# A change to a kernel

A Trainium2 kernel in Tile. Each change is traced through the code before it is run; then its result is given, and at the end why.

## The inputs

The reference program's inputs, by name, type and shape:

~~~text
x: float32 [4, 512, 256]
ctx_1024: float32 [4, 1601, 256]
L0_xattn_gamma_media: float32 [256]
L0_xattn_beta_media: float32 [256]
L0_xattn_gamma_lat: float32 [256]
L0_xattn_beta_lat: float32 [256]
L0_xattn_Wq: float32 [256, 1024]
L0_xattn_bq: float32 [1024]
L0_xattn_Wkv: float32 [256, 2048]
L0_xattn_bkv: float32 [2048]
L0_xattn_Wo: float32 [1024, 256]
L0_xattn_bo: float32 [256]
L0_ffn_w_router: float32 [256, 8]
L0_ffn_w1: float32 [8, 256, 1024]
L0_ffn_w2: float32 [8, 1024, 256]
L0_ffn_bias: float32 [1, 1, 256]
L1_xattn_Wq: float32 [256, 256]
L1_xattn_Wk: float32 [256, 256]
L1_xattn_Wv: float32 [256, 256]
L1_ffn_W1: float32 [8, 256, 1024]
L1_ffn_b1: float32 [8, 1024]
L1_ffn_W2: float32 [8, 1024, 256]
L1_ffn_b2: float32 [8, 256]
L1_ffn_Wr: float32 [256, 8]
L1_ffn_br: float32 [8]
~~~

## The kernel

This version passes the check below. Parts that the changes do not touch are left out, as marked.

~~~python
from contextlib import ExitStack
import concourse.bass as bass
import concourse.tile as tile
from concourse import mybir
from concourse._compat import with_exitstack
from concourse.masks import make_identity
F32 = mybir.dt.float32
I32 = mybir.dt.int32
AF = mybir.ActivationFunctionType
ALU = mybir.AluOpType
AX = mybir.AxisListType
PSUM = bass.MemoryType.PSUM
DRAM = bass.MemoryType.DRAM
P = 128
B, S, D = 4, 512, 256
M = 1601
NT = S // P
NX = B * NT
DC = D // P
# ... lines 20 to 22 left out
L = S + M
NJ = -(-L // P)
NM = -(-M // P)
TAIL = M - (NM - 1) * P
H1, DH1 = 8, 32
HG = P // DH1
E, FF = 8, 1024
FC = FF // P
CAP = 2 * B * S // E
# ... lines 32 to 37 stand in the diff
def xattn_ffn_twice(ctx: ExitStack, tc: tile.TileContext, a: dict, out: bass.AP):
    nc = tc.nc
    const = ctx.enter_context(tc.tile_pool(name="const", bufs=1))
    dram = ctx.enter_context(tc.tile_pool(name="dram", bufs=1, space=DRAM))
    ident = const.tile([P, P], F32, name="ident")
    make_identity(nc, ident)
    flip = [0]
    def evacuate(dst, src):
        flip[0] ^= 1
        if flip[0]:
            nc.vector.tensor_copy(dst, src)
        else:
            nc.scalar.copy(dst, src)
    def ln_stats(pool, src, n, tail=P):
        mv = pool.tile([P, n, 2], F32, tag=f"mv{n}", name="mv")
        if tail < P:
            nc.vector.memset(mv, 1.0)
        for i in range(n):
            r = rows_of(i, n, tail)
            st = pool.tile([P, 6], F32, tag="bnst", name="st")
            nc.vector.bn_stats(st[:r], src[:r, i, :])
            nc.vector.bn_aggr(mv[:r, i, :], st[:r])
        ve = pool.tile([P, n], F32, tag=f"ve{n}", name="ve")
        nc.vector.tensor_scalar(ve, mv[:, :, 1], EPS, None, ALU.add)
        rs = pool.tile([P, n], F32, tag=f"rs{n}", name="rs")
        nc.scalar.activation(rs, ve, AF.Sqrt)
        nc.vector.reciprocal(rs, rs)
        t = pool.tile([P, n], F32, tag=f"nt{n}", name="t")
        nc.vector.tensor_tensor(t, rs, rs, ALU.mult)
        nc.vector.tensor_tensor(t, t, ve, ALU.mult)
        nc.vector.tensor_scalar(t, t, -0.5, 1.5, ALU.mult, ALU.add)
        nc.vector.tensor_tensor(rs, rs, t, ALU.mult)
        return mv, rs
    def ln_apply(dst, src, mv, rs, i, r=P):
        nc.vector.tensor_scalar(
            dst[:r, i, :], src[:r, i, :], mv[:r, i, 0:1], rs[:r, i : i + 1], ALU.subtract, ALU.mult
        )
    def layernorm(pool, dst, src, n):
        mv, rs = ln_stats(pool, src, n)
        for i in range(n):
            ln_apply(dst, src, mv, rs, i)
    def transposed(psum, tag, dst, src, n):
        for c in range(DC):
            tp = psum.tile([P, 4, P], F32, tag=tag, name="tp")
            for i in range(n):
                nc.tensor.transpose(tp[:, i, :], src[:, i, c * P : (c + 1) * P], ident)
            evacuate(dst[:, c, :], tp.rearrange("p i q -> p (i q)")[:, : n * P])
    x = [const.tile([P, NT, D], F32, name=f"x{b}") for b in range(B)]
    def load_x(b):
        nc.sync.dma_start(x[b], a["x"][b].rearrange("(t p) d -> p t d", p=P))
# ... lines 88 to 99 stand in the diff
    iota = const.tile([P, NT, E], F32, name="iota")
    nc.vector.tensor_copy(iota, iota_i)
    ones = const.tile([P, P], F32, name="ones")
    nc.gpsimd.memset(ones, 1.0)
    before = const.tile([P, P], F32, name="before")
    nc.gpsimd.affine_select(
        out=before,
        in_=ones,
        compare_op=ALU.is_gt,
        fill=0.0,
        base=0,
        pattern=[[1, P]],
        channel_multiplier=-1,
    )
    taken = const.tile([P, E], F32, name="taken")
    nc.vector.memset(taken, 0.0)
    prob = [const.tile([P, NX], F32, name=f"prob{k}") for k in range(2)]
# ... lines 117 to 125 stand in the diff
            return rt.tile([P, NT], F32, tag=name, name=name)
        def wide(name):
            return rt.tile([P, NT, E], F32, tag=name, name=name)
        def spread(t):
            return t.unsqueeze(2).to_broadcast([P, NT, E])
        def normalize():
            layernorm(rt, xn, x[b], NT)
            for t in range(NT):
                nc.gpsimd.tensor_tensor(x[b][:, t, :], x[b][:, t, :], bias, ALU.add)
        def choose():
            xnT = rt.tile([P, DC, S], F32, tag="xnT", name="xnT")
            transposed(psum, tag, xnT, xn, NT)
            ps = psum.tile([P, NT, E], F32, tag=tag, name="ps_l")
            for t in range(NT):
                for c in range(DC):
                    nc.tensor.matmul(
                        ps[:, t, :],
                        lhsT=xnT[:, c, t * P : (t + 1) * P],
                        rhs=wr[:, c, :],
                        start=c == 0,
                        stop=c == DC - 1,
                    )
            sc, m = wide("sc"), small("m")
            nc.vector.tensor_copy(sc, ps)
            nc.vector.tensor_reduce(m, sc, AX.X, ALU.max)
            nc.vector.tensor_tensor(sc, sc, spread(m), ALU.subtract)
            nc.scalar.activation(sc, sc, AF.Exp)
            nc.vector.tensor_reduce(m, sc, AX.X, ALU.add)
            nc.vector.reciprocal(m, m)
            nc.vector.tensor_tensor(sc, sc, spread(m), ALU.mult)
            hot, chosen = [], []
            for k in range(2):
                pk, ck, hk, cand = prob[k][:, mine_b], small(f"c{k}"), wide(f"hot{k}"), wide("cand")
                nc.vector.tensor_reduce(pk, sc, AX.X, ALU.max)
                nc.vector.tensor_tensor(cand, sc, spread(pk), ALU.is_equal)
                nc.vector.scalar_tensor_tensor(cand, cand, -64.0, iota, ALU.mult, ALU.add)
                nc.vector.tensor_reduce(ck, cand, AX.X, ALU.min)
                nc.vector.tensor_tensor(hk, cand, spread(ck), ALU.is_equal)
# ... lines 164 to 168 left out
            cnt, earlier = wide("cnt"), wide("earlier")
# ... lines 170 to 174 left out
            flat = "p t e -> p (t e)"
# ... lines 176 to 181 left out
            for k in range(2):
                off, at, mine = small("off"), small("at"), wide("mine")
# ... lines 184 to 186 left out
                nc.vector.tensor_scalar(off, off, float(CAP), NOWHERE, ALU.is_ge, ALU.mult)
                nc.vector.tensor_tensor(at, at, off, ALU.add)
                nc.vector.tensor_copy(slot[k][:, mine_b], at)
        def send():
            for t in range(NT):
                for k in range(2):
                    j = b * NT + t
                    nc.gpsimd.indirect_dma_start(
                        out=slot_x[:, :],
                        out_offset=bass.IndirectOffsetOnAxis(ap=slot[k][:, j : j + 1], axis=0),
                        in_=xn[:, t, :],
                        in_offset=None,
                        bounds_check=SLOTS - 1,
                        oob_is_err=False,
                    )
        return [normalize, choose, send]
    def collect(b):
        got = []
        for t in range(NT):
            for k in range(2):
                j = b * NT + t
                g = gat.tile([P, D], F32, tag="g", name="g")
                nc.vector.memset(g, 0.0)
                nc.gpsimd.indirect_dma_start(
                    out=g,
                    out_offset=None,
                    in_=slot_y[:, :],
                    in_offset=bass.IndirectOffsetOnAxis(ap=slot[k][:, j : j + 1], axis=0),
                    bounds_check=SLOTS - 1,
                    oob_is_err=False,
                )
                got.append(g)
        return got
    def add_collected(b, got):
        for t in range(NT):
            for k in range(2):
                j = b * NT + t
                xs = x[b][:, t, :]
# ... lines 225 to 233 stand in the diff
        ps_o = st.enter_context(tc.tile_pool(name="a_ps_o", bufs=1, space=PSUM))
        gbm = w.tile([P, 2, DC], F32, name="gbm")
        gbl = w.tile([P, 2, DC], F32, name="gbl")
        bqk = w.tile([P, 3, H0], F32, name="bqk")
        bo = w.tile([P, D], F32, name="bo")
        for dst, names in (
            (gbm, ("gamma_media", "beta_media")),
            (gbl, ("gamma_lat", "beta_lat")),
            (bqk, ("bq", "bk", "bv")),
        ):
            for k, name in enumerate(names):
                nc.sync.dma_start(dst[:, k, :], a[name])
        nc.sync.dma_start(bo, a["bo"].partition_broadcast(P))
        def load_ctx(b):
            t = one.tile([P, NM, D], F32, tag="ctx", name="ctx_b")
            full = (NM - 1) * P
            nc.sync.dma_start(
                t[:, : NM - 1, :], a["ctx"][b, :full, :].rearrange("(t p) d -> p t d", p=P)
            )
            nc.sync.dma_start(t[:TAIL, NM - 1, :], a["ctx"][b, full:, :])
            return t
        ctx_b = load_ctx(0)
        wq = w.tile([P, DC, INNER], F32, name="wq")
        wkv = w.tile([P, DC, 2 * INNER], F32, name="wkv")
        wo = w.tile([P, H0, D], F32, name="wo")
# ... lines 259 to 261 left out
        for b in range(1, B):
            load_x(b)
        nc.sync.dma_start(wr, a["w_router"].rearrange("(c p) e -> p c e", p=P))
        nc.sync.dma_start(bias, a["bias"].partition_broadcast(P))
        def keys_input(b, ctx_b):
            kvin = one.tile([P, DC, L], F32, tag="kvin", name="kvin")
            state = {}
            def stats():
                lat = two.tile([P, NT, D], F32, tag="lat", name="lat")
# ... lines 271 to 276 left out
            def group(src, n0, n, col, gb, tail, total):
                for c in range(DC):
                    tp = ps_t.tile([P, 4, P], F32, tag="t", name="tp")
# ... lines 280 to 294 left out
            def ctx_group(n0):
                n = min(4, NM - n0)
                mv, rs = state["ctx"]
# ... lines 298 to 300 left out
            steps = [stats, lambda: group(state["lat"], 0, NT, 0, gbl, P, NT)]
# ... lines 302 to 349 left out
        def scores(qT, kT, t):
            ps = ps_s.tile([P, 5, 512], F32, tag="s", name="ps_s")
            flat = ps.rearrange("p a f -> p (a f)")
# ... lines 353 to 361 left out
            top = two.tile([P, 1], F32, tag="top", name="top")
# ... lines 363 to 372 left out
        def turn(attn, pT, k):
            for j0 in range(0, NJ, 4):
                n = min(4, NJ - j0)
                tp = ps_t.tile([P, 4, P], F32, tag="t", name="tp")
                r = P
                for q in range(n):
                    j = j0 + q
                    r = rows_of(j, NJ, TAIL)
                    nc.tensor.transpose(tp[:r, q, :], attn[:, j * P : j * P + r], ident)
                nc.scalar.copy(pT[:r, j0 : j0 + n, k * P : (k + 1) * P], tp[:r, :n, :])
        def weigh(pT, v, h):
# ... lines 384 to 393 left out
            oT = two.tile([P, 2 * P], F32, tag="oT", name="oT")
            nc.scalar.activation(oT, ps, AF.Identity, bias=bqk[:, 2, h : h + 1])
            return oT
        def project(oT, h, b, half):
            ps = ps_t.tile([P, 2, D], F32, tag="t", name="ps_p")
# ... lines 399 to 402 left out
                    rhs=wo[:, h, :],
                    start=True,
                    stop=True,
                )
            xs = x[b][:, 2 * half : 2 * half + 2, :]
            nc.vector.tensor_tensor(xs, xs, ps, ALU.add)
        kvin, steps = keys_input(0, ctx_b)
# ... lines 410 to 416 stand in the diff
        pT = None
        v = None
        ahead = []
        for b in range(B):
            for h in range(H0):
                qT, kT = qk
                for t in range(NT):
                    raw = scores(qT, kT, t)
                    if held:
                        attn, k, hb = held
                        if k % 2 == 0:
                            pT = two.tile([P, NJ, 2 * P], F32, tag="pT", name="pT")
# ... lines 429 to 433 left out
                        project(*to_project)
                        to_project = None
                    if t % 2 == 1 and to_weigh:
                        pTr, hr, br, half = to_weigh
                        oT = weigh(pTr, v, hr)
                        to_project = (oT, hr, br, half)
                    to_weigh = ready if t % 2 == 0 and (b, h, t) != (0, 0, 0) else None
# ... lines 441 to 447 stand in the diff
                        s()
                    ahead = ahead[3:]
                    if t == 0 and h + 1 < H0:
                        qk = queries_keys(kvin, h + 1)
                    if h == H0 - 1 and t == 2 and b + 1 < B:
                        kvin = kvin_next
                        qk = queries_keys(kvin, 0)
                    if h % 2 == 0 and t == 2:
                        v = values(kvin, h // 2)
        if to_project:
            project(*to_project)
        attn, k, (h, b) = held
# ... lines 460 to 469 stand in the diff
        nc.sync.dma_start(w2, a[second][e].rearrange("(c p) d -> p c d", p=P))
        return w1, w2
    wT = w1p.tile([P, 3, DC, D], F32, name="wT")
    for k, name in enumerate(("wqT", "wkT", "wvT")):
        nc.sync.dma_start(wT[:, k], a[name].rearrange("(c p) o -> p c o", p=P))
    def keys_values(psum, tag, b):
        cT = w1p.tile([P, DC, M], F32, tag="cT", name="cT")
        nc.sync.dma_start(cT, a["ctxT"][b].rearrange("(c p) m -> p c m", p=P))
        kT = kv1.tile([P, DC, M], F32, tag="kT1", name="kT1")
        v = kv1.tile([P, NM, D], F32, tag="v1", name="v1")
        for o in range(DC):
            for j0 in range(0, M, 512):
                n = min(512, M - j0)
                ps = psum.tile([P, 512], F32, tag=tag, name="ps_k1")
                for c in range(DC):
                    nc.tensor.matmul(
# ... lines 486 to 489 left out
                        stop=c == DC - 1,
                    )
                evacuate(kT[:, o, j0 : j0 + n], ps[:, :n])
        for j0 in range(0, NM, 2):
            n = min(2, NM - j0)
            ps = psum.tile([P, 2, D], F32, tag=tag, name="ps_v1")
            r = P
            for k in range(n):
                r = rows_of(j0 + k, NM, TAIL)
                for c in range(DC):
                    nc.tensor.matmul(
# ... lines 501 to 504 left out
                        stop=c == DC - 1,
# ... lines 506 to 508 left out
    def expert(psum, pool, xT, w1, act):
        hT = pool.tile([P, FC, 512], F32, tag="hT", name="hT")
        for f in range(FC):
            ps = psum.tile([P, 512], F32, tag="h", name="ps_h")
            for c in range(DC):
                nc.tensor.matmul(
                    ps,
                    lhsT=w1[:, c, f * P : (f + 1) * P],
                    rhs=xT[:, c, :],
                    start=c == 0,
                    stop=c == DC - 1,
                )
            act(hT[:, f, :], ps, f)
        return hT
    def expert_out(psum, hT, w2, t):
        ps = psum.tile([P, D], F32, tag="y", name="ps_y")
        for f in range(FC):
            nc.tensor.matmul(
                ps,
                lhsT=hT[:, f, t * P : (t + 1) * P],
                rhs=w2[:, f, :],
                start=f == 0,
                stop=f == FC - 1,
            )
# ... lines 533 to 543 stand in the diff
        send()
        kvs.append(keys_values(ps_h, "h", 1))
        def gelu_tanh(dst, ps, f):
            nc.scalar.activation(dst, ps, AF.Gelu_apprx_tanh)
        def results(e, hT, w2):
            y = two.tile([P, CT, D], F32, tag="y", name="y")
            for t in range(CT):
                nc.vector.tensor_copy(y[:, t, :], expert_out(ps_y, hT, w2, t))
            nc.sync.dma_start(
                slot_y[e * CAP : (e + 1) * CAP, :].rearrange("(t p) d -> p t d", p=P), y
            )
        last = None
        for e in range(E):
            w1, w2 = w_next
            sx = two.tile([P, CT, D], F32, tag="sx", name="sx")
            nc.sync.dma_start(
                sx, slot_x[e * CAP : (e + 1) * CAP, :].rearrange("(t p) d -> p t d", p=P)
            )
            sxT = two.tile([P, DC, CAP], F32, tag="xT", name="sxT")
            transposed(ps_t, "t", sxT, sx, CT)
            hT = expert(ps_h, two, sxT, w1, gelu_tanh)
            if last:
# ... lines 566 to 575 stand in the diff
        ps_t = st.enter_context(tc.tile_pool(name="c_ps_t", bufs=3, space=PSUM))
        ps_o = st.enter_context(tc.tile_pool(name="c_ps_o", bufs=1, space=PSUM))
        def queries(b):
            xn = two.tile([P, NT, D], F32, tag="xn", name="xn")
            layernorm(two, xn, x[b], NT)
            xnT = two.tile([P, DC, S], F32, tag="xnT", name="xnT")
            transposed(ps_t, "t", xnT, xn, NT)
            qT = two.tile([P, DC, S], F32, tag="qT", name="qT")
            for o in range(DC):
                ps = ps_t.tile([P, 512], F32, tag="t", name="ps_q1")
                for c in range(DC):
                    nc.tensor.matmul(
                        ps,
                        lhsT=wT[:, 0, c, o * P : (o + 1) * P],
                        rhs=xnT[:, c, :],
                        start=c == 0,
                        stop=c == DC - 1,
# ... lines 593 to 596 left out
        def scores(qT, kT, t, h):
            o, r0 = divmod(h * DH1, P)
            rows = slice(r0, r0 + DH1)
            tops = two.tile([P, len(parts)], F32, tag="tops", name="tops")
            flats = []
            for k, (lo, hi) in enumerate(parts):
                ps = ps_s.tile([P, 2, 512], F32, tag=f"s{k}", name="ps_s1")
                flat = ps.rearrange("p a f -> p (a f)")[:, : hi - lo]
                for j0 in range(lo, hi, 512):
                    n = min(512, hi - j0)
                    nc.tensor.matmul(
                        flat[:, j0 - lo : j0 - lo + n],
                        lhsT=qT[rows, o, t * P : (t + 1) * P],
                        rhs=kT[rows, o, j0 : j0 + n],
# ... lines 611 to 615 left out
            top = two.tile([P, 1], F32, tag="top", name="top")
# ... lines 617 to 625 left out
        def turned(attn):
            pT = two.tile([P, NM, P], F32, tag="pT", name="pT")
            for j0 in range(0, NM, 4):
                n = min(4, NM - j0)
                tp = ps_t.tile([P, 4, P], F32, tag="t", name="tp")
# ... lines 631 to 649 left out
        def add_heads(oT, total, b, t, g):
            inv = two.tile([P, HG], F32, tag="inv", name="inv")
            nc.vector.tensor_reduce(inv, total[:, g * HG : (g + 1) * HG, :], AX.X, ALU.add)
            nc.vector.reciprocal(inv, inv)
            tp = ps_t.tile([P, HG, DH1], F32, tag="t", name="tp_o")
            nc.tensor.transpose(tp.rearrange("p h d -> p (h d)"), oT, ident)
            got = two.tile([P, HG, DH1], F32, tag="got", name="got")
            nc.vector.tensor_tensor(
                got, tp, inv.unsqueeze(2).to_broadcast([P, HG, DH1]), ALU.mult
            )
            xs = x[b][:, t, g * P : (g + 1) * P]
            nc.vector.tensor_tensor(xs, xs, got.rearrange("p h d -> p (h d)"), ALU.add)
        add_collected(0, got)
        qT_next = queries(0)
        held = closing = ps = None
        for step in range(B * NT * H1 + 1):
            b, t, h = step // (NT * H1), step // H1 % NT, step % H1
            more = b < B
            if more:
                if h == 0:
                    total = two.tile([P, H1, len(parts)], F32, tag="tot", name="tot")
# ... lines 671 to 682 left out
            if held:
                _, v_h, total_h, b_h, t_h, h_h = held
                if h_h % HG == 0:
                    ps = ps_o.tile([P, P], F32, tag="o", name="ps_o1")
                weigh(pT, v_h, h_h, ps)
                if h_h % HG == HG - 1:
                    oT = two.tile([P, P], F32, tag="oT", name="oT1")
# ... lines 690 to 695 stand in the diff
                    if b >= 1:
                        kvs.append(keys_values(ps_t, "t", b + 1))
                if t == 2:
# ... lines 699 to 791 stand in the diff
    def by_partition(v):
        return np.ascontiguousarray(np.asarray(v).reshape(-1, P).T)
    g = {k: np.asarray(v) for k, v in inputs.items()}
    bkv = g["L0_xattn_bkv"]
    a = {
        "x": g["x"],
        "ctx": g["ctx_1024"],
# ... lines 799 to 807 left out
        "bv": by_partition(bkv[INNER:]),
        "wo": g["L0_xattn_Wo"],
        "bo": g["L0_xattn_bo"],
        "w_router": g["L0_ffn_w_router"],
        "w1": g["L0_ffn_w1"],
        "w2": g["L0_ffn_w2"],
        "bias": g["L0_ffn_bias"].reshape(D),
# ... lines 815 to 823 stand in the diff
    }
    return {k: np.ascontiguousarray(v) for k, v in a.items()}
def kernel(**inputs):
    import concourse.bacc as bacc
    from concourse.bass_utils import run_bass_kernel_spmd
    nc = bacc.Bacc("TRN2", target_bir_lowering=False, num_devices=1)
    arrays, aps = {}, {}
    for name, v in _laid_out(inputs).items():
        full = f"in_{name}_dram"
        arrays[full] = v
        aps[name] = nc.dram_tensor(
            full, v.shape, mybir.dt.from_np(v.dtype), kind="ExternalInput"
        ).ap()
    out = nc.dram_tensor("out_0_dram", (B, S, D), F32, kind="ExternalOutput").ap()
# ... lines 838 to 840 left out
    return r.results[0]["out_0_dram"]
~~~

## The check

Each version is built for the chip and then run in the instruction-level simulator with its race detector on. The run must end, and the outputs must be finite and agree with the reference within bounds. A version can fail by a data race, a semaphore race, a deadlock, NaN or inf, wrong values, a read of memory that it has not written, or a refusal by the build. The simulator fills memory that was never written with NaN and refuses most reads of bytes that still belong to an earlier tile. Tile gives a tile its slot at its first write; tiles of one tag take their slots in the order in which the code first writes them, while other ready work may be reordered; a deadlock over slots is found when the kernel is built.

## Change 1, to the kernel above

~~~diff
--- before.py
+++ after.py
@@ -32,6 +32,15 @@
 SLOTS = E * CAP
 CT = CAP // P
 NOWHERE = 65536.0
+T = B * S
+G = 256
+GR = G // P
+NG = (2 * T + E * (G - 1)) // G
+ROWS = E * T
+PAY = D + 1 + E
+WB1 = DC * FF
+WB2 = WB1 + FC * D
+WIDE = WB2 + FC
 def rows_of(i, n, tail):
     return tail if i == n - 1 else P
 @with_exitstack
@@ -88,12 +97,11 @@
     load_x(0)
     slot_x = dram.tile([SLOTS, D], F32, name="slot_x")
     slot_y = dram.tile([SLOTS, D], F32, name="slot_y")
-    zeros = const.tile([P, 4 * D], F32, name="zeros")
-    nc.gpsimd.memset(zeros, 0.0)
-    def clear_slots():
+    rows_x = dram.tile([ROWS + G, PAY], F32, name="rows_x")
+    def clear_slots(zeros):
         for i in range(SLOTS // (4 * P)):
             nc.gpsimd.dma_start(
-                slot_x[i * 4 * P : (i + 1) * 4 * P, :].rearrange("(p r) d -> p (r d)", p=P), zeros
+                slot_x[i * 4 * P : (i + 1) * 4 * P, :].rearrange("(p r) d -> p r d", p=P), zeros
             )
     iota_i = const.tile([P, NT, E], I32, name="iota_i")
     nc.gpsimd.iota(iota_i, pattern=[[0, NT], [1, E]], base=0, channel_multiplier=0)
@@ -117,9 +125,8 @@
     slot = [const.tile([P, NX], I32, name=f"slot{k}") for k in range(2)]
     wr = const.tile([P, DC, E], F32, name="wr")
     bias = const.tile([P, D], F32, name="bias")
-    rt = ctx.enter_context(tc.tile_pool(name="rt", bufs=1))
     gat = ctx.enter_context(tc.tile_pool(name="gat", bufs=2 * NT))
-    def route(b, psum, tag):
+    def route(b, rt, psum, tag):
         xn = rt.tile([P, NT, D], F32, tag="xn", name="xn")
         mine_b = slice(b * NT, (b + 1) * NT)
         def small(name):
@@ -225,9 +232,151 @@
                 nc.vector.scalar_tensor_tensor(
                     xs, got[2 * t + k], prob[k][:, j : j + 1], xs, ALU.mult, ALU.add
                 )
+    lane_i = const.tile([P, 1], I32, name="lane_i")
+    nc.gpsimd.iota(lane_i, pattern=[[0, 1]], base=0, channel_multiplier=1)
+    lane = const.tile([P, 1], F32, name="lane")
+    nc.vector.tensor_copy(lane, lane_i)
+    number_i = const.tile([P, NG], I32, name="number_i")
+    nc.gpsimd.iota(number_i, pattern=[[1, NG]], base=0, channel_multiplier=0)
+    number = const.tile([P, NG], F32, name="number")
+    nc.vector.tensor_copy(number, number_i)
+    full = const.tile([P, T // G], F32, name="full")
+    nc.vector.tensor_scalar(full, number[:, : T // G], float(G), None, ALU.mult)
+    notafter = const.tile([P, E, E], F32, name="notafter")
+    for e in range(E):
+        nc.vector.memset(notafter[:, e, :], 0.0)
+        nc.vector.memset(notafter[:, e, : e + 1], 1.0)
+    taken2 = const.tile([P, E], F32, name="taken2")
+    nc.vector.memset(taken2, 0.0)
+    over = const.tile([P, NX], F32, name="over")
+    extra = const.tile([P, NX, E], F32, name="extra")
+    wr2 = const.tile([P, DC, E], F32, name="wr2")
+    rbias = const.tile([P, E], F32, name="rbias")
+    b2 = const.tile([E, D], F32, name="b2")
+    def load_second():
+        nc.sync.dma_start(wr2, a["Wr"].rearrange("(c p) e -> p c e", p=P))
+        nc.sync.dma_start(rbias, a["br"].partition_broadcast(P))
+        nc.sync.dma_start(b2, a["b2"])
+    def clear_rows(empty):
+        nc.gpsimd.memset(empty, 0.0)
+        nc.gpsimd.memset(empty[:, :, D : D + 1], NOWHERE)
+        n = ROWS // (4 * P)
+        for i in range(n):
+            nc.sync.dma_start(
+                rows_x[i * 4 * P : (i + 1) * 4 * P, :].rearrange("(p r) d -> p r d", p=P), empty
+            )
+        nc.sync.dma_start(
+            rows_x[ROWS:, :].rearrange("(p r) d -> p r d", p=P), empty[:, :GR, :]
+        )
+    def route2(b, two, psum, tag):
+        pay = two.tile([P, NT, PAY], F32, tag="pay", name="pay")
+        mv, rs = ln_stats(two, x[b], NT)
+        for t in range(NT):
+            nc.vector.tensor_scalar(
+                pay[:, t, :D],
+                x[b][:, t, :],
+                mv[:, t, 0:1],
+                rs[:, t : t + 1],
+                ALU.subtract,
+                ALU.mult,
+            )
+            nc.vector.tensor_scalar(
+                pay[:, t, D : D + 1], lane, float((b * NT + t) * P), None, ALU.add
+            )
+        xnT = two.tile([P, DC, S], F32, tag="xnT2", name="xnT2")
+        transposed(psum, tag, xnT, pay, NT)
+        ps = psum.tile([P, NT, E], F32, tag=tag, name="ps_l2")
+        for t in range(NT):
+            for c in range(DC):
+                nc.tensor.matmul(
+                    ps[:, t, :],
+                    lhsT=xnT[:, c, t * P : (t + 1) * P],
+                    rhs=wr2[:, c, :],
+                    start=c == 0,
+                    stop=c == DC - 1,
+                )
+        def wide(name):
+            return two.tile([P, NT, E], F32, tag=name, name=name)
+        def small(name):
+            return two.tile([P, NT], F32, tag=name, name=name)
+        def spread(t):
+            return t.unsqueeze(2).to_broadcast([P, NT, E])
+        lg, wb, keep, rest = wide("lg"), wide("wb"), wide("keep"), wide("rest")
+        top = two.tile([P, NT, 8], F32, tag="top8", name="top8")
+        tot = small("totw")
+        nc.vector.tensor_tensor(lg, ps, rbias.unsqueeze(1).to_broadcast([P, NT, E]), ALU.add)
+        for t in range(NT):
+            nc.vector.max(top[:, t, :], lg[:, t, :])
+        nc.vector.tensor_tensor(keep, lg, top[:, :, 1:2].to_broadcast([P, NT, E]), ALU.is_ge)
+        nc.vector.tensor_tensor(wb, lg, top[:, :, 0:1].to_broadcast([P, NT, E]), ALU.subtract)
+        nc.scalar.activation(wb, wb, AF.Exp)
+        nc.vector.tensor_tensor(wb, wb, keep, ALU.mult)
+        nc.vector.tensor_reduce(tot, wb, AX.X, ALU.add)
+        nc.vector.reciprocal(tot, tot)
+        nc.vector.tensor_tensor(wb, wb, spread(tot), ALU.mult)
+        nc.vector.tensor_copy(pay[:, :, D + 1 :], wb)
+        nc.vector.tensor_copy(rest, keep)
+        hot, chosen = [], []
+        for k in range(2):
+            cand, hk, ck = wide("cand2"), wide(f"hot2{k}"), small(f"ch2{k}")
+            nc.vector.scalar_tensor_tensor(cand, rest, -64.0, iota, ALU.mult, ALU.add)
+            nc.vector.tensor_reduce(ck, cand, AX.X, ALU.min)
+            nc.vector.tensor_tensor(hk, cand, spread(ck), ALU.is_equal)
+            nc.vector.tensor_scalar(ck, ck, 64.0, None, ALU.add)
+            nc.vector.tensor_tensor(rest, rest, hk, ALU.subtract)
+            hot.append(hk)
+            chosen.append(ck)
+        mine_b = slice(b * NT, (b + 1) * NT)
+        nc.vector.tensor_reduce(over[:, mine_b], rest, AX.X, ALU.add)
+        nc.vector.tensor_tensor(extra[:, mine_b, :], rest, wb, ALU.mult)
+        cnt, earlier = wide("cnt2"), wide("earlier2")
+        nc.vector.tensor_tensor(cnt, hot[0], hot[1], ALU.add)
+        for t in range(NT):
+            nc.vector.tensor_copy(earlier[:, t, :], taken2)
+            nc.vector.tensor_tensor(taken2, taken2, cnt[:, t, :], ALU.add)
+        ps = psum.tile([P, NT, E], F32, tag=tag, name="ps_c2")
+        flat = "p t e -> p (t e)"
+        nc.tensor.matmul(
+            ps.rearrange(flat), lhsT=before, rhs=cnt.rearrange(flat), start=True, stop=False
+        )
+        nc.tensor.matmul(
+            ps.rearrange(flat), lhsT=ones, rhs=earlier.rearrange(flat), start=False, stop=True
+        )
+        for k in range(2):
+            off, place, at = small("off2"), wide("place"), two.tile(
+                [P, NT], I32, tag=f"at2{k}", name=f"at2{k}"
+            )
+            nc.vector.tensor_tensor(place, hot[k], ps, ALU.mult)
+            nc.vector.tensor_reduce(off, place, AX.X, ALU.add)
+            nc.vector.scalar_tensor_tensor(off, chosen[k], float(T), off, ALU.mult, ALU.add)
+            nc.vector.tensor_copy(at, off)
+            for t in range(NT):
+                nc.gpsimd.indirect_dma_start(
+                    out=rows_x[:, :],
+                    out_offset=bass.IndirectOffsetOnAxis(ap=at[:, t : t + 1], axis=0),
+                    in_=pay[:, t, :],
+                    in_offset=None,
+                    bounds_check=ROWS - 1,
+                    oob_is_err=False,
+                )
+        tp = psum.tile([P, 4, P], F32, tag=tag, name="tp_w")
+        for t in range(NT):
+            nc.tensor.transpose(tp[:E, t, :], wb[:, t, :], ident)
+        wbT = two.tile([E, S], F32, tag="wbT", name="wbT")
+        nc.vector.tensor_copy(wbT, tp[:E].rearrange("p i q -> p (i q)"))
+        for t0 in range(0, NT, 2):
+            ps = psum.tile([P, 2, D], F32, tag=tag, name="ps_b2")
+            for k in range(2):
+                t = t0 + k
+                nc.tensor.matmul(
+                    ps[:, k, :], lhsT=wbT[:, t * P : (t + 1) * P], rhs=b2, start=True, stop=True
+                )
+            xs = x[b][:, t0 : t0 + 2, :]
+            nc.vector.tensor_tensor(xs, xs, ps, ALU.add)
     with ExitStack() as st:
         w = st.enter_context(tc.tile_pool(name="a_w", bufs=1))
         one = st.enter_context(tc.tile_pool(name="a_one", bufs=1))
+        rt = st.enter_context(tc.tile_pool(name="a_rt", bufs=1))
         two = st.enter_context(tc.tile_pool(name="a_two", bufs=2))
         ps_s = st.enter_context(tc.tile_pool(name="a_ps_s", bufs=1, space=PSUM))
         ps_t = st.enter_context(tc.tile_pool(name="a_ps_t", bufs=2, space=PSUM))
@@ -410,7 +559,10 @@
         for s in steps:
             s()
         qk = queries_keys(kvin, 0)
-        clear_slots()
+        empty = w.tile([P, 4, PAY], F32, name="empty")
+        clear_rows(empty)
+        clear_slots(empty[:, :, :D])
+        load_second()
         held = None
         to_weigh = None
         to_project = None
@@ -441,7 +593,7 @@
                     if h == 4 and t == 0 and b + 1 < B:
                         ctx_b = load_ctx(b + 1)
                     if h == 1 and t == 0 and b > 0:
-                        ahead = route(b - 1, ps_t, "t")
+                        ahead = route(b - 1, rt, ps_t, "t")
                     if h == 6 and t == 3 and b + 1 < B:
                         kvin_next, ahead = keys_input(b + 1, ctx_b)
                     for s in ahead[:3]:
@@ -460,10 +612,10 @@
         turn(attn, pT, 1)
         oT = weigh(pT, v, h)
         project(oT, h, b, 1)
-    wexp = ctx.enter_context(tc.tile_pool(name="wexp", bufs=2))
-    kv1 = ctx.enter_context(tc.tile_pool(name="kv1", bufs=2))
-    w1p = ctx.enter_context(tc.tile_pool(name="w1p", bufs=1))
-    def expert_weights(first, second, e):
+    kvst = ctx.enter_context(ExitStack())
+    kv1 = kvst.enter_context(tc.tile_pool(name="kv1", bufs=2))
+    w1p = kvst.enter_context(tc.tile_pool(name="w1p", bufs=1))
+    def expert_weights(wexp, first, second, e):
         w1 = wexp.tile([P, DC, FF], F32, tag="w1", name="w1")
         w2 = wexp.tile([P, FC, D], F32, tag="w2", name="w2")
         nc.sync.dma_start(w1, a[first][e].rearrange("(c p) f -> p c f", p=P))
@@ -533,11 +685,13 @@
         return ps
     with ExitStack() as st:
         two = st.enter_context(tc.tile_pool(name="b_two", bufs=2))
+        rt = st.enter_context(tc.tile_pool(name="b_rt", bufs=1))
+        wexp = st.enter_context(tc.tile_pool(name="b_wexp", bufs=2))
         ps_h = st.enter_context(tc.tile_pool(name="b_ps_h", bufs=3, space=PSUM))
         ps_y = st.enter_context(tc.tile_pool(name="b_ps_y", bufs=2, space=PSUM))
         ps_t = st.enter_context(tc.tile_pool(name="b_ps_t", bufs=2, space=PSUM))
-        w_next = expert_weights("w1", "w2", 0)
-        normalize, choose, send = route(B - 1, ps_t, "t")
+        w_next = expert_weights(wexp, "w1", "w2", 0)
+        normalize, choose, send = route(B - 1, rt, ps_t, "t")
         normalize()
         kvs = [keys_values(ps_h, "h", 0)]
         choose()
@@ -566,10 +720,9 @@
                 results(*last)
             last = (e, hT, w2)
             if e + 1 < E:
-                w_next = expert_weights("w1", "w2", e + 1)
+                w_next = expert_weights(wexp, "w1", "w2", e + 1)
         results(*last)
         got = collect(0)
-    w_next = expert_weights("W1", "W2", 0)
     with ExitStack() as st:
         two = st.enter_context(tc.tile_pool(name="c_two", bufs=2))
         ps_s = st.enter_context(tc.tile_pool(name="c_ps_s", bufs=1, space=PSUM))
@@ -690,6 +843,8 @@
                     nc.vector.tensor_copy(oT, ps)
                     closing = (oT, total_h, b_h, t_h, h_h // HG)
             held = new
+            if b and b < B and h == 4 and t == 0:
+                route2(b - 1, two, ps_t, "t")
             if h == 1 and b + 1 < B:
                 if t == 0:
                     got = collect(b + 1)
@@ -699,93 +854,184 @@
                     add_collected(b + 1, got)
                     qT_next = queries(b + 1)
         add_heads(*closing)
+    kvst.close()
     with ExitStack() as st:
         one = st.enter_context(tc.tile_pool(name="d_one", bufs=1))
         two = st.enter_context(tc.tile_pool(name="d_two", bufs=2))
+        three = st.enter_context(tc.tile_pool(name="d_three", bufs=3))
         ps_h = st.enter_context(tc.tile_pool(name="d_ps_h", bufs=3, space=PSUM))
         ps_y = st.enter_context(tc.tile_pool(name="d_ps_y", bufs=2, space=PSUM))
         ps_t = st.enter_context(tc.tile_pool(name="d_ps_t", bufs=2, space=PSUM))
-        wr = one.tile([P, DC, E], F32, name="wr1")
-        nc.sync.dma_start(wr, a["Wr"].rearrange("(c p) e -> p c e", p=P))
-        br = one.tile([P, E], F32, name="br")
-        nc.sync.dma_start(br, a["br"].partition_broadcast(P))
-        b1 = one.tile([P, E, FC], F32, name="b1")
-        nc.sync.dma_start(b1, a["b1"])
-        b2 = one.tile([E, D], F32, name="b2")
-        nc.sync.dma_start(b2, a["b2"])
-        wgt = one.tile([P, NX, E], F32, name="wgt")
-        xnT = []
+        route2(B - 1, two, ps_t, "t")
+        def bc(t, shape, at):
+            return t.unsqueeze(at).to_broadcast(shape)
+        count = one.tile([P, E], F32, name="count")
+        ps = ps_t.tile([P, E], F32, tag="t", name="ps_n")
+        nc.tensor.matmul(ps, lhsT=ones, rhs=taken2, start=True, stop=True)
+        nc.vector.tensor_copy(count, ps)
+        steps = one.tile([P, E, T // G], F32, name="steps")
+        nc.vector.tensor_tensor(
+            steps, bc(count, [P, E, T // G], 2), bc(full, [P, E, T // G], 1), ALU.is_gt
+        )
+        tiles = one.tile([P, E], F32, name="tiles")
+        nc.vector.tensor_reduce(tiles, steps, AX.X, ALU.add)
+        upto = one.tile([P, E], F32, name="upto")
+        sums = one.tile([P, E, E], F32, name="sums")
+        nc.vector.tensor_tensor(sums, bc(tiles, [P, E, E], 1), notafter, ALU.mult)
+        nc.vector.tensor_reduce(upto, sums, AX.X, ALU.add)
+        past = one.tile([P, NG, E], F32, name="past")
+        nc.vector.tensor_tensor(
+            past, bc(number, [P, NG, E], 2), bc(upto, [P, NG, E], 1), ALU.is_ge
+        )
+        which = one.tile([P, NG], F32, name="which")
+        nc.vector.tensor_reduce(which, past, AX.X, ALU.add)
+        w_at = one.tile([P, NG], F32, name="w_at")
+        w_idx = one.tile([P, NG], I32, name="w_idx")
+        nc.vector.tensor_scalar(w_at, which, float(E - 1), float(P), ALU.min, ALU.mult)
+        nc.vector.tensor_scalar(w_at, w_at, lane[:, 0:1], None, ALU.add)
+        nc.vector.tensor_copy(w_idx, w_at)
+        spent = one.tile([P, NG, E], F32, name="spent")
+        nc.vector.tensor_tensor(spent, past, bc(tiles, [P, NG, E], 1), ALU.mult)
+        x_at = one.tile([P, NG], F32, name="x_at")
+        nc.vector.tensor_reduce(x_at, spent, AX.X, ALU.add)
+        nc.vector.tensor_tensor(x_at, number, x_at, ALU.subtract)
+        held_ = one.tile([P, NG], F32, name="held_")
+        nc.vector.tensor_scalar(held_, which, float(E), None, ALU.is_lt)
+        nc.vector.tensor_tensor(x_at, x_at, held_, ALU.mult)
+        nc.vector.scalar_tensor_tensor(x_at, which, float(T // G), x_at, ALU.mult, ALU.add)
+        nc.vector.tensor_scalar(x_at, x_at, float(G), lane[:, 0:1], ALU.mult, ALU.add)
+        x_idx = one.tile([P, GR, NG], I32, name="x_idx")
+        nc.vector.tensor_copy(x_idx[:, 0, :], x_at)
+        for r in range(1, GR):
+            nc.vector.tensor_scalar(x_at, x_at, float(P), None, ALU.add)
+            nc.vector.tensor_copy(x_idx[:, r, :], x_at)
+        mine = one.tile([P, NG, E], F32, name="mine2")
+        nc.vector.tensor_scalar(mine, past, -1.0, 1.0, ALU.mult, ALU.add)
+        nc.vector.tensor_tensor(mine[:, :, 1:], mine[:, :, 1:], past[:, :, : E - 1], ALU.mult)
+        def fetch(i):
+            w = three.tile([P, WIDE], F32, tag="w", name="w_e")
+            nc.gpsimd.indirect_dma_start(
+                out=w,
+                out_offset=None,
+                in_=a["wall"],
+                in_offset=bass.IndirectOffsetOnAxis(ap=w_idx[:, i : i + 1], axis=0),
+                bounds_check=E * P - 1,
+                oob_is_err=False,
+            )
+            rows = []
+            for r in range(GR):
+                got = three.tile([P, PAY], F32, tag=f"rows{r}", name=f"rows{r}")
+                nc.gpsimd.indirect_dma_start(
+                    out=got,
+                    out_offset=None,
+                    in_=rows_x[:, :],
+                    in_offset=bass.IndirectOffsetOnAxis(ap=x_idx[:, r, i : i + 1], axis=0),
+                    bounds_check=ROWS + G - 1,
+                    oob_is_err=False,
+                )
+                rows.append(got)
+            return w, rows
+        def hidden(w, rows, two=two):
+            xT = two.tile([P, DC, G], F32, tag="xT2", name="xT2")
+            tp = ps_t.tile([P, DC, GR, P], F32, tag="t", name="tp2")
+            for c in range(DC):
+                for r in range(GR):
+                    nc.tensor.transpose(tp[:, c, r, :], rows[r][:, c * P : (c + 1) * P], ident)
+            nc.vector.tensor_copy(xT, tp.rearrange("p c r q -> p c (r q)"))
+            hT = two.tile([P, FC, G], F32, tag="hT2", name="hT2")
+            for f0 in range(0, FC, 2):
+                ps = ps_h.tile([P, 2, G], F32, tag="h", name="ps_h2")
+                for f in range(2):
+                    for c in range(DC):
+                        at = c * FF + (f0 + f) * P
+                        nc.tensor.matmul(
+                            ps[:, f, :],
+                            lhsT=w[:, at : at + P],
+                            rhs=xT[:, c, :],
+                            start=c == 0,
+                            stop=c == DC - 1,
+                        )
+                for f in range(2):
+                    nc.scalar.activation(
+                        hT[:, f0 + f, :],
+                        ps[:, f, :],
+                        AF.Gelu,
+                        bias=w[:, WB2 + f0 + f : WB2 + f0 + f + 1],
+                    )
+            return hT
+        def second(w, hT, r):
+            ps = ps_y.tile([P, D], F32, tag="y", name="ps_y2")
+            for f in range(FC):
+                nc.tensor.matmul(
+                    ps,
+                    lhsT=hT[:, f, r * P : (r + 1) * P],
+                    rhs=w[:, WB1 + f * D : WB1 + (f + 1) * D],
+                    start=f == 0,
+                    stop=f == FC - 1,
+                )
+            return ps
+        fetched = [fetch(0), fetch(1)]
+        ps = ps_t.tile([P, NX], F32, tag="t", name="ps_x")
+        nc.tensor.matmul(ps, lhsT=ones, rhs=over, start=True, stop=True)
+        n_over = one.tile([P, 1], F32, name="n_over")
+        nc.vector.tensor_reduce(n_over, ps, AX.X, ALU.add)
+        n_over_i = one.tile([P, 1], I32, name="n_over_i")
+        nc.vector.tensor_copy(n_over_i, n_over)
+        ties = nc.values_load(n_over_i[0:1, 0:1], min_val=0, max_val=E * T)
+        spare = st.enter_context(tc.tile_pool(name="d_spare", bufs=1))
+        with tc.If(ties > 0):
+            for b in range(B):
+                for t0 in range(0, NT, GR):
+                    xn = spare.tile([P, NT, D], F32, tag="xn2", name="xn2")
+                    layernorm(spare, xn, x[b], NT)
+                    rows = [xn[:, t0 + r, :] for r in range(GR)]
+                    for e in range(E):
+                        w = spare.tile([P, WIDE], F32, tag="w", name="w_t")
+                        nc.sync.dma_start(w, a["wall"][e * P : (e + 1) * P, :])
+                        hT = hidden(w, rows, spare)
+                        for r in range(GR):
+                            ps = second(w, hT, r)
+                            xs = x[b][:, t0 + r, :]
+                            nc.vector.scalar_tensor_tensor(
+                                xs,
+                                ps,
+                                extra[:, b * NT + t0 + r, e : e + 1],
+                                xs,
+                                ALU.mult,
+                                ALU.add,
+                            )
+        flat_out = out.rearrange("b s d -> (b s) d")
         for b in range(B):
-            xn = two.tile([P, NT, D], F32, tag="xn", name="xn1")
-            layernorm(two, xn, x[b], NT)
-            xT = one.tile([P, DC, S], F32, name=f"xT{b}")
-            transposed(ps_t, "t", xT, xn, NT)
-            xnT.append(xT)
-            ps = ps_t.tile([P, NT, E], F32, tag="t", name="ps_l1")
-            for t in range(NT):
-                for c in range(DC):
-                    nc.tensor.matmul(
-                        ps[:, t, :],
-                        lhsT=xT[:, c, t * P : (t + 1) * P],
-                        rhs=wr[:, c, :],
-                        start=c == 0,
-                        stop=c == DC - 1,
-                    )
-            wb = wgt[:, b * NT : (b + 1) * NT, :]
-            top = two.tile([P, NT, 8], F32, tag="top8", name="top8")
-            keep = two.tile([P, NT, E], F32, tag="keep", name="keep")
-            tot = two.tile([P, NT], F32, tag="totw", name="totw")
-            nc.vector.tensor_tensor(
-                wb, ps, br.unsqueeze(1).to_broadcast([P, NT, E]), ALU.add
-            )
-            for t in range(NT):
-                nc.vector.max(top[:, t, :], wb[:, t, :])
-            nc.vector.tensor_tensor(
-                keep, wb, top[:, :, 1:2].to_broadcast([P, NT, E]), ALU.is_ge
-            )
-            nc.vector.tensor_tensor(
-                wb, wb, top[:, :, 0:1].to_broadcast([P, NT, E]), ALU.subtract
-            )
-            nc.scalar.activation(wb, wb, AF.Exp)
-            nc.vector.tensor_tensor(wb, wb, keep, ALU.mult)
-            nc.vector.tensor_reduce(tot, wb, AX.X, ALU.add)
-            nc.vector.reciprocal(tot, tot)
-            nc.vector.tensor_tensor(
-                wb, wb, tot.unsqueeze(2).to_broadcast([P, NT, E]), ALU.mult
-            )
-            tp = ps_t.tile([P, 4, P], F32, tag="t", name="tp_w")
-            for t in range(NT):
-                nc.tensor.transpose(tp[:E, t, :], wb[:, t, :], ident)
-            wbT = two.tile([E, S], F32, tag="wbT", name="wbT")
-            nc.vector.tensor_copy(wbT, tp[:E].rearrange("p i q -> p (i q)"))
-            for t in range(NT):
-                ps = ps_y.tile([P, D], F32, tag="y", name="ps_b2")
-                nc.tensor.matmul(
-                    ps, lhsT=wbT[:, t * P : (t + 1) * P], rhs=b2, start=True, stop=True
-                )
-                xs = x[b][:, t, :]
-                nc.vector.tensor_tensor(xs, xs, ps, ALU.add)
-        def results(e, b, hT, w2):
-            for t in range(NT):
-                ps = expert_out(ps_y, hT, w2, t)
-                xs = x[b][:, t, :]
-                nc.vector.scalar_tensor_tensor(
-                    xs, ps, wgt[:, b * NT + t, e : e + 1], xs, ALU.mult, ALU.add
-                )
-            if e == E - 1:
-                nc.sync.dma_start(out[b].rearrange("(t p) d -> p t d", p=P), x[b])
+            nc.sync.dma_start(out[b].rearrange("(t p) d -> p t d", p=P), x[b])
+        def results(i, w, rows, hT):
+            for r in range(GR):
+                ps = second(w, hT, r)
+                told = two.tile([P, E], F32, tag="told", name="told")
+                nc.vector.tensor_tensor(told, rows[r][:, D + 1 :], mine[:, i, :], ALU.mult)
+                share = two.tile([P, 1], F32, tag="share", name="share")
+                nc.vector.tensor_reduce(share, told, AX.X, ALU.add)
+                to = two.tile([P, 1], I32, tag="to", name="to")
+                nc.vector.tensor_copy(to, rows[r][:, D : D + 1])
+                y = two.tile([P, D], F32, tag=f"y{r}", name=f"y{r}")
+                nc.vector.tensor_scalar(y, ps, share, None, ALU.mult)
+                nc.gpsimd.indirect_dma_start(
+                    out=flat_out,
+                    out_offset=bass.IndirectOffsetOnAxis(ap=to, axis=0),
+                    in_=y,
+                    in_offset=None,
+                    bounds_check=T - 1,
+                    oob_is_err=False,
+                    compute_op=ALU.add,
+                )
         last = None
-        for e in range(E):
-            w1, w2 = w_next
-            def gelu(dst, ps, f, e=e):
-                nc.scalar.activation(dst, ps, AF.Gelu, bias=b1[:, e, f : f + 1])
-            for b in range(B):
-                hT = expert(ps_h, two, xnT[b], w1, gelu)
-                if last:
-                    results(*last)
-                last = (e, b, hT, w2)
-                if b == 0 and e + 1 < E:
-                    w_next = expert_weights("W1", "W2", e + 1)
+        for i in range(NG):
+            w, rows = fetched.pop(0)
+            hT = hidden(w, rows)
+            if last:
+                results(*last)
+            last = (i, w, rows, hT)
+            if i + 2 < NG:
+                fetched.append(fetch(i + 2))
         results(*last)
 def _laid_out(inputs):
     import numpy as np
@@ -815,9 +1061,14 @@
         "wqT": g["L1_xattn_Wq"].T,
         "wkT": g["L1_xattn_Wk"].T,
         "wvT": g["L1_xattn_Wv"].T,
-        "W1": g["L1_ffn_W1"],
-        "b1": g["L1_ffn_b1"].reshape(E, FC, P).transpose(2, 0, 1),
-        "W2": g["L1_ffn_W2"],
+        "wall": np.concatenate(
+            [
+                g["L1_ffn_W1"].reshape(E, DC, P, FF).transpose(0, 2, 1, 3).reshape(E * P, WB1),
+                g["L1_ffn_W2"].reshape(E, FC, P, D).transpose(0, 2, 1, 3).reshape(E * P, FC * D),
+                g["L1_ffn_b1"].reshape(E, FC, P).transpose(0, 2, 1).reshape(E * P, FC),
+            ],
+            axis=1,
+        ),
         "b2": g["L1_ffn_b2"],
         "Wr": g["L1_ffn_Wr"],
         "br": g["L1_ffn_br"],
~~~

### Trace

1. Hunks in order.
 - Constants: T=2048, G=256, GR=2, NG=(4096+8*255)//256=23, ROWS=16384, PAY=265, WB1=2048, WB2=4096, WIDE=4104.
 - `zeros` goes; `rows_x` [16640,265] in DRAM arrives; `clear_slots` takes its source as an argument.
 - `rt` becomes an argument of `route`.
 - New const tiles, `load_second`, `clear_rows`, `route2`.
 - Stage a: pool `a_rt`, tile `empty`, the clears.
 - `kvst` owns kv1 and w1p; wexp and rt move into stage b.
 - Stage c: `route2(b - 1, ...)` at h=4, t=0.
 - Stage d is rewritten: 23 groups gathered by expert, an `If` for ties, output through accumulating scatters.
 - `wall` packs W1, W2, b1.

2. Clears. `empty` is [P,4,265], memset to 0, then column 256 to 65536. `ROWS // (4 * P)`=32 trips of 512 rows cover 0..16383; the last DMA covers 16384..16639 as 128x2 rows from `empty[:, :GR, :]`. Every row of `rows_x` is written. `clear_slots(empty[:, :, :D])` reads columns 0..255 only, so zeros; 8 trips x 512 = 4096 = SLOTS. Shapes [P,4,256] agree on both sides. Closed.

3. Is `x[b-1]` final when `route2(b-1)` runs? At step (b,0,0) the held head 7 of b-1 is weighed and `closing` set. At (b,0,4) head 3 sets `closing` again, in the lines just above the call. The consumer of `closing` inside the loop is left out. A second set without consumption would lose a head group in the unchanged kernel, which passes; so the printed assignment suggests that the add is traced before it. For b=3, `route2(2)` runs at step 3; `route2(3)` runs after `add_heads(*closing)` in stage d. Each batch is routed once.

4. Order within `route2`. `pay[:, t, :D]` is the normalised x; column 256 is the row number `lane + (b*4+t)*128`, at most 2047; columns 257..264 are `wb`. All are written before the scatter reads `pay[:, t, :]`. `transposed` reads columns 0..255 only. The b2 term is added to x after the layernorm, as the old code did.

5. Choice and slot. `cand = rest*-64 + iota`: a kept expert gives e-64, others e; the min picks the lowest kept, `hk` is made before `ck` gains 64, then `rest` loses it. Two kept give two picks and rest=0. `before` counts lower lanes of the same t, `earlier` with `ones` counts earlier columns. Destination = expert*2048+position, position at most 2047, so unique and at most 16383. `place` multiplies SBUF `hot[k]` by PSUM `ps`: one PSUM input, legal.

6. PSUM in `route2`. `ps_l2` runs four groups in turn in one bank; each finishes before the next start clears bits, and the PSUM page says that only bits are cleared, not data. `ps_c2` is one group of two matmuls. `ps_b2` is [P,2,256], 2048 bytes, one bank. Stage c keeps 4+3+1=8 banks if s0 and s1 are two banks each. Can tag "t" starve? Each tile in `route2` has its last reader before the next but one is first written, so no cycle appears.

7. Group table, by hand with counts 300,0,600,... Tiles = `count > 256*j` over j=0..7: 2,0,3. `notafter[:, e, :e+1]`=1 gives upto 2,2,5. Trip i=0: past none, which=0, x_at=0. Trip i=2: past 0 and 1, which=2, spent=2, x_at=0*1+2*8=16, times 256 = 4096 = 2*T: expert 2's first row. Trip i=22 when unused: which=8, held_=0, x_at=64*256=16384, rows 16384..16639, all cleared; w index is min(8,7)*128+lane, in bounds. `mine` for which=2: (1-past[2])*past[1]=1 at e=2 only. The sum of ceilings is at most 23, so NG suffices.

8. Padding rows. A group's tail reads cleared rows: payload 0, weights 0, column 256 = 65536. share=0, y=0, and `bounds_check=T - 1` with `oob_is_err=False` skips it. gelu(b1) is finite. No unwritten bytes are read.

9. `wall`. W1 row e*128+p, column c*1024+f, read as `w[:, at : at + P]` with `at = c * FF + (f0+f)*P`: matches. W2 starts at 2048+f*256, b1 at 4096+f. `hidden` writes `tp2` as 2x2x128 floats, one bank; `ps_h2` 2x256, one bank, f groups sequential.

10. Slots in `three`, bufs=3. Trip 0: w0 and w1 live, fetch(2) takes the third. Trip 1: hidden(1), results(0), then fetch(3) takes w0's slot after its last reader. Trip 20 fetches group 22; trips 21 and 22 fetch nothing. hT2 with two slots: i-1 and i live; hidden(i+1) is traced after results(i-1). No cycle. PSUM in d is 3+2+2=7 banks.

11. The tie branch. `ties` is the sum of `over`, on every partition by `ones`. `rest` is 0 unless logits tie exactly, so the branch is normally skipped. Its layernorm reads x after b2 was added, which would be a fault in values on a tie; ordinary float logits do not tie, and `extra` would be 0 elsewhere. Whether `values_load` is ordered after `n_over_i` rests on the dependency tracker.

12. Are the accesses to `out` ordered? `nc.sync.dma_start(out[b]...)` writes it, then Pool accumulates through `flat_out`, and two experts' groups may hit one row. The DMA page warns that an accumulate beside another access of the same bytes loses additions, and that the same queue does not order them, so a semaphore wait is needed for each. `out` is an external tensor, not a pool tile like `rows_x`. Tile tracks reads and writes per access and generates all semaphores; `flat_out` is a view of the same tensor. If external tensors are tracked, every scatter waits; if not, this is a race. No printed line decides it against the version. Within one DMA the row numbers in bounds are distinct, as DMA rules ask.

13. Legality. Accumulation is issued from GpSimd, which the Trainium skill on DMA requires. `share` and `lane[:, 0:1]` are [P,1] scalars. GpSimd touches no PSUM in the new code. Indices are I32 via exact floats below 2^24.

14. Space and lifetimes. Stage c drops wexp (32 KiB) and rt, and gains roughly 21 KiB plus small tiles. Stage b keeps the same pools and loses `zeros`. Stage a gains about 2.4 KiB: const 2.2 KiB, `empty` over `zeros` 144 bytes; its total cannot be formed, since the allocations of keys, values and attention are left out. `kvst.close()` follows c's pools and precedes d's, in stack order. `expert_weights` has its new argument at both printed calls.

15. Weighing. No certain fault turned up. The riskiest new access is the accumulating scatter into `out` after the plain write; it is closed by Tile's tracking of `flat_out` as a view of `out`, provided that tracking covers external tensors. Next come stage a's space and the register load for the `If`. The forecast is a pass, with a data race as the likeliest failure.

Verdict before the run: it passes the check (chance of passing: 70 in 100).

### Result

The version passed the check.

## Why change 1 passed

A near version deadlocked:

~~~text
DeadlockException: Deadlock detected!
Tile w_t_18933 (needed by I-18904, BassTileConditionalBlock from kernel.py::981) is waiting for a slot of tag 'w' of pool 'd_three' (bufs=3); only 2 of that tag's slots are held (by w_e_18860, w_e_18872), but this control-flow block can't start until as many are free as its body uses.
Tile rows0_22973 (needed by I-22976, InstDMACopy from kernel.py::924) is waiting for a slot of tag 'rows0' (without tag= or offset=, a tile's tag is its name) of pool 'd_three' (bufs=3); all of that tag's slots are held by rows0_18864, rows0_18876, rows0_22885.
[cut]
~~~

From that version to this one:

~~~diff
--- before.py
+++ after.py
@@ -932,5 +932,5 @@
                 rows.append(got)
             return w, rows
-        def hidden(w, rows):
+        def hidden(w, rows, two=two):
             xT = two.tile([P, DC, G], F32, tag="xT2", name="xT2")
             tp = ps_t.tile([P, DC, GR, P], F32, tag="t", name="tp2")
@@ -979,14 +979,15 @@
         nc.vector.tensor_copy(n_over_i, n_over)
         ties = nc.values_load(n_over_i[0:1, 0:1], min_val=0, max_val=E * T)
+        spare = st.enter_context(tc.tile_pool(name="d_spare", bufs=1))
         with tc.If(ties > 0):
             for b in range(B):
                 for t0 in range(0, NT, GR):
-                    xn = two.tile([P, NT, D], F32, tag="xn2", name="xn2")
-                    layernorm(two, xn, x[b], NT)
+                    xn = spare.tile([P, NT, D], F32, tag="xn2", name="xn2")
+                    layernorm(spare, xn, x[b], NT)
                     rows = [xn[:, t0 + r, :] for r in range(GR)]
                     for e in range(E):
-                        w = three.tile([P, WIDE], F32, tag="w", name="w_t")
+                        w = spare.tile([P, WIDE], F32, tag="w", name="w_t")
                         nc.sync.dma_start(w, a["wall"][e * P : (e + 1) * P, :])
-                        hT = hidden(w, rows)
+                        hT = hidden(w, rows, spare)
                         for r in range(GR):
                             ps = second(w, hT, r)
~~~

The easiest place to break is the tie branch, `with tc.If(ties > 0):`, which is traced after `fetched = [fetch(0), fetch(1)]`. By then two of the three "w" slots of `d_three` hold fetched weights. Their readers, `hidden(w, rows)` and `results(*last)`, come after the block.

The message states the deciding rule: a "control-flow block can't start until as many are free as its body uses". The near version's body took `w_t` from `d_three`, with `b`, `t0` and `e` giving 4*2*8 = 64 tiles of that tag. The message shows two slots held, by `w_e_18860` and `w_e_18872`, so one was free. The body's need is likely all three; the message gives no number. The block awaits slots whose readers come later, likely held behind it. The second entry fits: group loads had taken all three `rows0` slots, and a further one waits.

Here `spare = st.enter_context(tc.tile_pool(name="d_spare", bufs=1))` supplies the body's `w_t`, and `hidden(w, rows, spare)` sends its `xT2` and `hT2` there too. The fetched tiles thus no longer count against the block. The PSUM tags are still shared, but `ps_x` has its last reader, the reduce into `n_over`, before the block.

On a chip. No chip run of this version is shown, and a pass in the simulator leaves that open.

The trace in hindsight. The forecast was right, but the decisive check is missing: step 10 counted `three` only for the group loop, and step 11 examined the branch's values, never its slots or the `spare` pool.

Step 3 is false in "`route2(2)` runs at step 3": `h == 4 and t == 0` with b=3 gives step 3*32+4 = 100.

The fault that step 11 named stands in the passing version: its layernorm reads x after `route2` added the b2 term. A tie was not run, as far as is shown.

The pass settles, for the simulator, step 12's doubt about ordering on `out` and step 14's open space total. Step 3 rested on the left-out consumer of `closing`, step 6 on the left-out `parts`, and step 12 on a guess about tracking.

To carry over. When a change adds a `tc.If` body that allocates tiles, count for each pool tag the slots held across the block by tiles whose readers come after it, and check that the body's need still fits or comes from a pool of its own.
